# A change to a kernel

A Trainium2 kernel in raw Bass. Each change is traced through the code before it is run; then its result is given, and at the end why.

## The inputs

From the reference program:

~~~python
kernel_name = 'mk_adj_preln_d2_adj_r2_643c5d'
_drawn_inputs = setup_inputs
def setup_inputs(seed: int=0):
    np.random.seed(seed)
    _w = jnp.asarray
    def _rec_inputs():
        import jax
        import jax.numpy as jnp
        _gk = jax.random.key(seed)
        x = -0.000929 + 1 * jax.random.normal(jax.random.fold_in(_gk, 1), (4096, 128), jnp.float32)
        _w = (1.0 + jnp.arange(4096, dtype=jnp.float32)) ** (-0.5)
        _w = _w / _w.mean()
        _pij = jnp.clip(0.00195312 * _w[:, None] * _w[None, :], 0.0, 1.0)
        _a = jax.random.uniform(jax.random.fold_in(_gk, 2), (4096, 4096)) < _pij
        _a = jnp.logical_or(_a, jnp.eye(4096, dtype=bool))
        _af = _a.astype(jnp.float32)
        _af = _af * jax.random.uniform(jax.random.fold_in(_gk, 3), (4096, 4096), jnp.float32, 0.05, 1)
        adj = _af
        return (x, adj)
    x, adj = _rec_inputs()
    def _L0_gnn_setup():
        import jax, jax.numpy as jnp
        import numpy as np
        N, E, D = (4096, 4096, 128)
        key = jax.random.key(seed)
        k1, k2 = jax.random.split(key)
        X = jax.random.normal(k1, (N, D), dtype=jnp.float32)
        H = jax.random.uniform(k2, (N, E), dtype=jnp.float32)
        return {'X': X, 'H': H}
    _L0_gnn_all = _L0_gnn_setup()
    _L0_gnn_in = {k: v for k, v in _L0_gnn_all.items() if k in ()}
    del _L0_gnn_all
    def _L1_gnn_setup():
        import jax, jax.numpy as jnp
        import numpy as np
        N = 8192
        U = 128
        AVG_DEGREE = 32
        key = jax.random.key(seed)
        kx, ka, kw = jax.random.split(key, 3)
        x = jax.random.normal(kx, (N, U), dtype=jnp.float32)
        adj = (jax.random.uniform(ka, (N, N)) < AVG_DEGREE / N).astype(jnp.float32)
        W = jax.random.normal(kw, (U, U), dtype=jnp.float32) * 0.05
        b = jnp.zeros((U,), dtype=jnp.float32)
        return {'x': x, 'adj': adj, 'W': W, 'b': b}
    _L1_gnn_all = _L1_gnn_setup()
    _L1_gnn_in = {k: v for k, v in _L1_gnn_all.items() if k in ('W', 'b')}
    del _L1_gnn_all
    return {'x': x, 'adj': adj, 'L1_gnn_W': _L1_gnn_in['W'], 'L1_gnn_b': _L1_gnn_in['b']}
def setup_inputs(seed=0):
    import zlib
    import numpy as np
    out = dict(_drawn_inputs(seed))
    spreads = {'L1_gnn_b': (0.0, 0.1)}
    factors = {}
    for name, (base, spread) in spreads.items():
        noise = np.random.default_rng([zlib.crc32(name.encode()), seed]).standard_normal(out[name].shape)
        drawn = base * np.exp(spread * noise) if base else spread * noise
        out[name] = jnp.asarray(drawn.astype(out[name].dtype))
    for name, factor in factors.items():
        out[name] = (out[name] * factor).astype(out[name].dtype)
    return out
~~~

## The kernel

This version passes the check below.

~~~python
import concourse.bass as bass
from concourse import mybir
from contextlib import ExitStack
P = 128
N = 4096
NT = N // P
EPS = 1e-5
FLT_MAX = 3.4028234663852886e38
QUARTERS = 4
QC = N // QUARTERS
PAIRS = NT // 2
RAW1 = 5
RISE = 14
RING1 = 5
HEAD = ((0, 4), (4, 16), (16, 32))
WHOLE1 = (0, 1, 4, 7, 10, 13, 15)
WHOLE1_LAST = (0, 1, 4, 7, 10, 12, 13, 14, 15)
WHOLE1_FIRST = (0, 1, 2, 3, 4, 5, 7, 10, 13, 15)
LATE_ROWS = (2, 3, 5)
SPLIT_ROWS = (6, 8, 9, 11, 12, 14) + LATE_ROWS
NODES_AT = (3, 6, 9, 12)
SB = 32
BC = QC // (P // SB)
GROUP = 512
GB = GROUP // SB
GROUPS = N // GROUP
UC = 2
QU = 4
QT = QU * UC
WHOLE3 = (0, 3, 6, 9, 12, 15)
SPLIT3 = tuple(j for j in range(QUARTERS * QU) if j not in WHOLE3)
RAW3 = 4
TURN = 5
RING3 = 3
ORDER = (0, 1, 2, 3, 4, 5, 6, 7, 7, 6, 0, 1, 2, 3, 4, 5)
FIRST = ((0, 0), (0, 1), (0, 2), (1, 0), (1, 1), (1, 2), (0, 3), (1, 3))
PIECES = FIRST + tuple((n, q) for n in range(2, 2 * GROUPS) for q in range(QUARTERS))
SWEEP2 = GROUPS * QUARTERS
UNITS3 = QU * len(PIECES)
EARLY3 = (60, 61, 62, 63)
AHEAD3 = (1, 2)
PIECE0_SP, PIECE0_ACT = (53, 55), (53, 56)
KEPT = range(SWEEP2, SWEEP2 + RAW3)
STORE_AT = (47, 55, 63)
SP_BLOCKS, ACT_BLOCKS = (0, 1), (2, 3)
def build(nc, x_in, adj, w_in, b_in, out):
    f32, f32r = mybir.dt.float32, mybir.dt.float32r
    ALU, ACT = mybir.AluOpType, mybir.ActivationFunctionType
    x_tiles = x_in.rearrange("(t p) d -> p t d", p=P)
    adj_tiles = adj.rearrange("(t p) c -> p t c", p=P)
    adj_blocks = adj.rearrange("(t p) c -> p t c", p=SB)
    nodes = "(q b m c) d -> q b c m d"
    x_nodes = x_in.rearrange(nodes, q=QUARTERS, b=P // SB, m=QT, c=SB)
    out_nodes = out.rearrange(nodes, q=QUARTERS, b=P // SB, m=QT, c=SB)
    ctx = ExitStack()
    with ctx:
        def sb(name, shape, dt=f32, into=ctx):
            return into.enter_context(nc.sbuf_tensor(name, shape, dt))
        def ps(name, shape):
            return ctx.enter_context(nc.psum_tensor(name, shape, f32))
        def sem(name):
            return ctx.enter_context(nc.semaphore(name))
        x = sb("x", [P, NT, P])
        ident = sb("ident", [P, P])
        w = sb("w", [P, P])
        bias = sb("bias", [P, P])
        ones = sb("ones", [P, 2])
        consts = sb("consts", [P, 3])
        f2_hi = sb("f2_hi", [P, UC * len(SPLIT3), P], f32r)
        f2_lo = sb("f2_lo", [P, UC * len(SPLIT3), P], f32r)
        f2_w = sb("f2_w", [P, UC * len(WHOLE3), P])
        stats = sb("stats", [P, 16, 6])
        mv = sb("mv", [P, NT, 2])
        norm = sb("norm", [P, 4, NT])
        deg, inv_deg = sb("deg", [P, QT]), sb("inv_deg", [P, QT])
        sweep1, sweep2 = ExitStack(), ExitStack()
        a_hi = sb("a_hi", [P, RING1, QC], f32r, into=sweep1)
        a_lo = sb("a_lo", [P, RING1, QC], f32r, into=sweep1)
        h_hi = sb("h_hi", [P, 2 * len(SPLIT_ROWS), P], f32r, into=sweep1)
        h_lo = sb("h_lo", [P, 2 * len(SPLIT_ROWS), P], f32r, into=sweep1)
        raw1 = sb("raw1", [P, RAW1, 2, QC], into=sweep1)
        h = sb("h", [P, NT, P], into=sweep1)
        msgT = sb("msgT", [P, QC], into=sweep1)
        degs = sb("degs", [P, QC], into=sweep1)
        u = sb("u", [P, QT, P], into=sweep1)
        sweep1.close()
        raw3 = {n: sb(f"raw3_{n}", [P, GB, BC], into=sweep2) for n in (1, 2)}
        at_hi = sb("at_hi", [P, RING3, UC, GROUP], f32r, into=sweep2)
        at_lo = sb("at_lo", [P, RING3, UC, GROUP], f32r, into=sweep2)
        spare = sb("spare", [P, 512], into=sweep2)
        raw3[3] = sb("raw3_3", [P, GB, BC], into=sweep2)
        f3_hi = sb("f3_hi", [P, UC * len(SPLIT3), P], f32r, into=sweep2)
        f3_lo = sb("f3_lo", [P, UC * len(SPLIT3), P], f32r, into=sweep2)
        f3_w = sb("f3_w", [P, UC * len(WHOLE3), P], into=sweep2)
        nT = sb("nT", [P, 2, QC], into=sweep2)
        zs = sb("zs", [P, 2, QT, P], into=sweep2)
        gap = sb("gap", [P, 5 * 512], into=sweep2)
        raw3[0] = sb("raw3_0", [P, GB, BC], into=sweep2)
        turned = sb("turned", [P, TURN, UC, GROUP], into=sweep2)
        sweep2.close()
        m_ps = ps("m_ps", [P, QC])
        dg = ps("dg", [P, 2, QC])
        tp = ps("tp", [P, 2, 512])
        x_loaded = [sem(f"x_loaded{b}") for b in range(len(HEAD))]
        nodes_loaded = [sem(f"nodes_loaded{q}") for q in range(QUARTERS)]
        w_loaded, b_loaded = sem("w_loaded"), sem("b_loaded")
        consts_set, consts_ready = sem("consts_set"), sem("consts_ready")
        raw1_loaded = [sem(f"raw1_loaded{n}") for n in range(RAW1)]
        mv_ready = sem("mv_ready")
        norm_ready = sem("norm_ready")
        h_ready = sem("h_ready")
        h_lo_ready = sem("h_lo_ready")
        late_rounded = sem("late_rounded")
        hi1_done, lo1_done = sem("hi1_done"), sem("lo1_done")
        deg_added = sem("deg_added")
        degs_ready = sem("degs_ready")
        main1_done, rest1_done = sem("main1_done"), sem("rest1_done")
        half_done = sem("half_done")
        msgT_copied = sem("msgT_copied")
        msg_turned = sem("msg_turned")
        inv_ready = sem("inv_ready")
        u_ready = sem("u_ready")
        relu_done = sem("relu_done")
        h2_ready = sem("h2_ready")
        dve_step, act_step, pool_step = sem("dve_step"), sem("act_step"), sem("pool_step")
        raw3_loaded = [sem(f"raw3_loaded{n}") for n in range(RAW3)]
        t3_done = sem("t3_done")
        hi3_done, lo3_done = sem("hi3_done"), sem("lo3_done")
        main3_done, rest3_done = sem("main3_done"), sem("rest3_done")
        n_copied = sem("n_copied")
        xw_done = sem("xw_done")
        z_ready = sem("z_ready")
        x1_split, x1_ready = sem("x1_split"), sem("x1_ready")
        silu_done = sem("silu_done")
        y_ready = sem("y_ready")
        y_out = [sem("y_out0"), sem("y_out1")]
        block = ctx.enter_context(nc.Block())
        def whole1(v):
            return v % PAIRS in {0: WHOLE1_FIRST, QUARTERS - 1: WHOLE1_LAST}.get(v // PAIRS, WHOLE1)
        splits1 = [v for v in range(QUARTERS * PAIRS) if not whole1(v)]
        def split1(v):
            return splits1.index(v)
        def split_before(v):
            return sum(s < v for s in splits1)
        def whole3(unit):
            return PIECES[unit // QU][1] * QU + unit % QU in WHOLE3
        splits3 = [unit for unit in range(UNITS3) if not whole3(unit)]
        def split3(unit):
            return splits3.index(unit)
        def last_unit(n):
            return max(QU * i + QU - 1 for i in range(len(PIECES)) if PIECES[i][0] == n)
        def first_unit(n):
            return min(QU * i for i in range(len(PIECES)) if PIECES[i][0] == n)
        def piece_loads(i):
            return i // RAW3 + (1 if i < SWEEP2 else 0)
        def pair_of(n):
            return n // 2
        def group_after(unit, later):
            ends = [n for n in range(2 * GROUPS) if last_unit(n) == unit - later]
            return ends[0] if ends else None
        def compact(tiles, kind):
            return UC * kind.index(tiles // UC) + tiles % UC
        def split_tiles(q):
            return sum(UC for j in SPLIT3 if j < q * QU)
        def turned_free(eng, unit):
            back = unit - TURN
            if back >= 0:
                if whole3(back):
                    eng.wait_ge(main3_done, back + 1)
                else:
                    eng.wait_ge(lo3_done, split3(back) + 1)
        def raw3_free(eng, i):
            if i in (1, 2):
                eng.wait_ge(main1_done, splits1[-1] + 1)
                eng.wait_ge(lo1_done, 2 * len(splits1))
                eng.wait_ge(rest1_done, len(splits1))
            elif i == 3:
                eng.wait_ge(main1_done, QUARTERS * PAIRS - 2)
                eng.wait_ge(deg_added, QUARTERS * PAIRS - 2)
            elif i >= RAW3:
                eng.wait_ge(t3_done, QU * (i - RAW3 + 1))
        def load3(eng, i, blocks):
            n, q = PIECES[i]
            rows = slice(ORDER[n] * GB, (ORDER[n] + 1) * GB)
            raw3_free(eng, i)
            for b in blocks:
                eng.dma_start(raw3[i % RAW3][b * SB:(b + 1) * SB],
                              adj_blocks[:, rows, q * QC + b * BC:q * QC + (b + 1) * BC])\
                   .then_inc(raw3_loaded[i % RAW3], 16)
        def parts(r):
            return (0, 1) if r == GROUPS - 1 else (0,)
        def tiles(r, part):
            n = QT // len(parts(r))
            return slice(part * n, (part + 1) * n)
        def store(eng, r, part, blocks):
            q, m = ORDER[2 * r] // 2, tiles(r, part)
            eng.wait_ge(y_ready, r - QUARTERS + part + 1)
            for b in blocks:
                eng.dma_start(out_nodes[q, b][:, m], zs[b * SB:(b + 1) * SB, r % 2, m]).then_inc(y_out[r % 2], 16)
        def turned_nodes(dst, half=None):
            blocks = slice(0, P // SB) if half is None else slice(2 * half, 2 * half + 2)
            return dst.rearrange("p (m b c) -> p b m c", b=P // SB, c=SB)[:, blocks]
        def natural(src):
            return src.rearrange("p (b m c) -> p b m c", m=QT, c=SB)
        @block.sync
        def _(sp):
            def load1(v):
                q, k = v // PAIRS, v % PAIRS
                if v >= RAW1:
                    back = v - RAW1
                    sp.wait_ge(deg_added, back + 1)
                    if whole1(back):
                        sp.wait_ge(main1_done, back + 1)
                    else:
                        sp.wait_ge(lo1_done, 2 * split1(back) + 2)
                sp.dma_start(raw1[:, v % RAW1], adj_tiles[:, 2 * k:2 * k + 2, q * QC:(q + 1) * QC])\
                  .then_inc(raw1_loaded[v % RAW1], 16)
            for b, (lo, hi) in enumerate(HEAD):
                sp.dma_start(h[:, lo:hi], x_tiles[:, lo:hi]).then_inc(x_loaded[b], 16)
                load1(b)
            for v in range(len(HEAD), QUARTERS * PAIRS):
                load1(v)
                if v in PIECE0_SP:
                    load3(sp, 0, SP_BLOCKS[PIECE0_SP.index(v):][:1])
                if v % PAIRS in NODES_AT:
                    q, b = v // PAIRS, NODES_AT.index(v % PAIRS)
                    sp.dma_start(x[b * SB:(b + 1) * SB, q * QT:(q + 1) * QT], x_nodes[q, b])\
                      .then_inc(nodes_loaded[q], 16)
            for i in range(1, len(PIECES)):
                if i not in KEPT:
                    load3(sp, i, SP_BLOCKS)
                if i in STORE_AT:
                    store(sp, GROUPS // 2 + STORE_AT.index(i), 0, range(P // SB))
            for part in parts(GROUPS - 1):
                store(sp, GROUPS - 1, part, SP_BLOCKS)
            for r in (0, 1):
                sp.wait_ge(y_out[r], 16 * (P // SB) * sum(len(parts(n)) for n in range(QUARTERS + r, GROUPS, 2)))
        @block.tensor
        def _(pe):
            def main1(v, half):
                q, k = v // PAIRS, v % PAIRS
                cols = slice(half * 512, (half + 1) * 512)
                acc = m_ps[:, cols]
                if half == 0:
                    pe.wait_ge(raw1_loaded[v % RAW1], 16 * (v // RAW1 + 1))
                    if whole1(v):
                        pe.wait_ge(h_ready, 2 * k + 2)
                    else:
                        pe.wait_ge(h_lo_ready, SPLIT_ROWS.index(k) + 1)
                if k == 0 and q > 0:
                    pe.wait_ge(msgT_copied, 2 * (q - 1) + half + 1)
                for i in range(2):
                    first = k == 0 and i == 0
                    if whole1(v):
                        last = k == PAIRS - 1 and i == 1 and whole1(v - 1)
                        mm = pe.matmul(acc, h[:, 2 * k + i], raw1[:, v % RAW1, i, cols], start=first, stop=last)
                    else:
                        r, s = 2 * SPLIT_ROWS.index(k) + i, 2 * split1(v) + i
                        if half == 0:
                            pe.wait_ge(hi1_done, s + 1)
                        pe.matmul(acc, h_hi[:, r], a_hi[:, s % RING1, cols], start=first, stop=False)
                        mm = pe.matmul(acc, h_lo[:, r], a_hi[:, s % RING1, cols], start=False, stop=False)
                if half == 1:
                    mm.then_inc(main1_done, 1)
                elif k == PAIRS - 1 and whole1(v - 1):
                    mm.then_inc(half_done, 1)
            def rest1(v, half):
                k = v % PAIRS
                cols = slice(half * 512, (half + 1) * 512)
                for i in range(2):
                    r, s = 2 * SPLIT_ROWS.index(k) + i, 2 * split1(v) + i
                    if half == 0:
                        pe.wait_ge(lo1_done, s + 1)
                    mm = pe.matmul(m_ps[:, cols], h_hi[:, r], a_lo[:, s % RING1, cols], start=False,
                                   stop=k == PAIRS - 2 and i == 1)
                if half == 0 and k == PAIRS - 2:
                    mm.then_inc(half_done, 1)
                if half == 1:
                    mm.then_inc(rest1_done, 1)
            def pair1(v):
                before = v % PAIRS > 0 and not whole1(v - 1)
                if v % PAIRS == PAIRS - 1:
                    for half in range(2):
                        main1(v, half)
                        if before:
                            rest1(v - 1, half)
                else:
                    main1(v, 0)
                    main1(v, 1)
                    if before:
                        rest1(v - 1, 0)
                        rest1(v - 1, 1)
            def turn_message(q, part):
                if part == 0:
                    pe.wait_ge(degs_ready, q + 1)
                    pe.wait_ge(u_ready, 2 * q)
                    for m in range(QT):
                        mm = pe.matmul(tp[:, 1, m:m + 1], degs[:, m * P:(m + 1) * P],
                                       ones[:, 0:1], start=True, stop=True)
                    mm.then_inc(msg_turned, 1)
                    pe.wait_ge(msgT_copied, 2 * q + 2)
                else:
                    pe.wait_ge(inv_ready, q + 1)
                for m in range(QT // 2):
                    t = part * (QT // 2) + m
                    mm = pe.transpose(tp[:, part, m * P:(m + 1) * P], msgT[:, t * P:(t + 1) * P], ident[:, :])
                mm.then_inc(msg_turned, 1)
            def main3(unit):
                n, q = PIECES[unit // QU]
                j = q * QU + unit % QU
                f_hi, f_lo, f_w = (f2_hi, f2_lo, f2_w) if n < GROUPS else (f3_hi, f3_lo, f3_w)
                acc = dg[:, 0, (n % 2) * 512:(n % 2 + 1) * 512]
                first = unit == first_unit(n)
                if first and n < 2:
                    pe.wait_ge(degs_ready, QUARTERS)
                elif first:
                    pe.wait_ge(n_copied, n - 1)
                if n == 0 and unit % QU == 0:
                    pe.wait_ge(h2_ready, q + 1)
                if n == GROUPS and unit % QU == 0:
                    pe.wait_ge(x1_ready, q + 1)
                if whole3(unit):
                    pe.wait_ge(t3_done, unit + 1)
                    for c in range(UC):
                        mm = pe.matmul(acc, f_w[:, UC * WHOLE3.index(j) + c], turned[:, unit % TURN, c],
                                       start=first and c == 0, stop=False)
                else:
                    s, r = split3(unit) % RING3, UC * SPLIT3.index(j)
                    pe.wait_ge(hi3_done, split3(unit) + 1)
                    for c in range(UC):
                        pe.matmul(acc, f_hi[:, r + c], at_hi[:, s, c], start=first and c == 0, stop=False)
                        mm = pe.matmul(acc, f_lo[:, r + c], at_hi[:, s, c], start=False, stop=False)
                mm.then_inc(main3_done, 1)
            def rest3(unit):
                n, q = PIECES[unit // QU]
                s, r = split3(unit) % RING3, UC * SPLIT3.index(q * QU + unit % QU)
                f_hi = f2_hi if n < GROUPS else f3_hi
                pe.wait_ge(lo3_done, split3(unit) + 1)
                for c in range(UC):
                    mm = pe.matmul(dg[:, 0, (n % 2) * 512:(n % 2 + 1) * 512], f_hi[:, r + c], at_lo[:, s, c],
                                   start=False, stop=unit + 1 == last_unit(n) and c == UC - 1)
                mm.then_inc(rest3_done, 1)
            def xw(r):
                pe.wait_ge(n_copied, 2 * r + 2)
                pe.wait_ge(z_ready, r)
                for part in parts(r):
                    for m in range(QT)[tiles(r, part)]:
                        mm = pe.matmul(m_ps[:, m * P:(m + 1) * P], nT[:, r % 2, m * P:(m + 1) * P], w[:, :],
                                       start=True, stop=True)
                    mm.then_inc(xw_done, 1)
            pe.wait_ge(consts_ready, 1)
            for _ in range(RISE):
                pe.matmul(tp[:, 0, 0:P], ident[:, :], ident[:, :], start=True, stop=True)
            for v in range(QUARTERS * PAIRS):
                pair1(v)
                if v >= PAIRS and v % PAIRS == 2:
                    turn_message(v // PAIRS - 1, 0)
                if v >= PAIRS and v % PAIRS == 9:
                    turn_message(v // PAIRS - 1, 1)
            pe.wait_ge(w_loaded, 16)
            for unit in range(UNITS3):
                main3(unit)
                if unit > 0 and not whole3(unit - 1):
                    rest3(unit - 1)
                if unit == 1:
                    turn_message(QUARTERS - 1, 0)
                if unit == 7:
                    turn_message(QUARTERS - 1, 1)
                ended = group_after(unit, 4)
                if ended is not None and ended % 2 == 1:
                    xw(pair_of(ended))
            xw(GROUPS - 1)
        @block.scalar
        def _(act):
            act.dma_start(w[:, :], w_in).then_inc(w_loaded, 16)
            act.dma_start(bias[:, :], b_in.rearrange("(a d) -> a d", a=1).to_broadcast([P, P])).then_inc(b_loaded, 16)
            def relu(dst, src, t):
                return act.activation(dst, src, ACT.Relu, bias=norm[:, 3, t:t + 1], scale=norm[:, 2, t:t + 1])
            def norm_rows(k):
                for b in range(len(HEAD)):
                    if HEAD[b][0] == 2 * k:
                        act.wait_ge(norm_ready, b + 1)
                for t in (2 * k, 2 * k + 1):
                    if k in splits1:
                        relu(h_hi[:, 2 * SPLIT_ROWS.index(k) + t % 2], h[:, t], t)
                    relu(h[:, t], h[:, t], t).then_inc(h_ready, 1)
            def round_late(k):
                r = 2 * SPLIT_ROWS.index(k)
                act.wait_ge(h_ready, 2 * k + 2)
                act.activation(h_hi[:, r:r + 2], h[:, 2 * k:2 * k + 2], ACT.Copy).then_inc(late_rounded, 1)
            def hi1(v):
                act.wait_ge(raw1_loaded[v % RAW1], 16 * (v // RAW1 + 1))
                for i in range(2):
                    s = 2 * split1(v) + i
                    if s >= RING1:
                        act.wait_ge(main1_done, splits1[(s - RING1) // 2] + 1)
                        act.wait_ge(lo1_done, s - RING1 + 1)
                    act.activation(a_hi[:, s % RING1], raw1[:, v % RAW1, i], ACT.Copy).then_inc(hi1_done, 1)
            def copy_message(q):
                act.wait_ge(msg_turned, 3 * q)
                act.wait_ge(half_done, q + 1)
                act.activation(turned_nodes(msgT[:, :], 0), natural(m_ps[:, 0:512]), ACT.Copy).then_inc(msgT_copied, 1)
                act.wait_ge(main1_done, (q + 1) * PAIRS)
                act.wait_ge(rest1_done, split_before((q + 1) * PAIRS))
                act.activation(turned_nodes(msgT[:, :], 1), natural(m_ps[:, 512:1024]), ACT.Copy).then_inc(msgT_copied, 1)
            def relu2(q):
                act.wait_ge(norm_ready, len(HEAD) + q + 1)
                act.wait_ge(h2_ready, q)
                for m in range(QT):
                    t = q * QT + m
                    if t // UC in SPLIT3:
                        relu(f2_hi[:, compact(t, SPLIT3)], x[:, t], t)
                        ins = relu(u[:, compact(t, SPLIT3) - split_tiles(q)], x[:, t], t)
                    else:
                        ins = relu(f2_w[:, compact(t, WHOLE3)], x[:, t], t)
                ins.then_inc(relu_done, 1)
            def hi3(unit):
                s = split3(unit)
                act.wait_ge(t3_done, unit + 1)
                if s == 0:
                    act.wait_ge(main1_done, splits1[-1] + 1)
                    act.wait_ge(rest1_done, len(splits1))
                if s >= RING3:
                    act.wait_ge(main3_done, splits3[s - RING3] + 1)
                    act.wait_ge(lo3_done, s - RING3 + 1)
                act.activation(at_hi[:, s % RING3], turned[:, unit % TURN], ACT.Copy).then_inc(hi3_done, 1)
            def copy_n(n):
                r = pair_of(n)
                act.wait_ge(main3_done, last_unit(n) + 1)
                act.wait_ge(rest3_done, split3(last_unit(n) - 1) + 1)
                act.wait_ge(xw_done, r - 1) if r >= 2 else None
                half = ORDER[n] % 2
                act.activation(turned_nodes(nT[:, r % 2], half),
                               natural(dg[:, 0, (n % 2) * 512:(n % 2 + 1) * 512]), ACT.Copy).then_inc(n_copied, 1)
            def silu(r, part=0):
                z = zs[:, r % 2, tiles(r, part)]
                act.wait_ge(z_ready, r + part + 1)
                act.activation(z, z, ACT.Silu).then_inc(silu_done, 1)
            def x1_hi(r):
                act.wait_ge(silu_done, r + 1)
                for mm in range(QU):
                    j, tiles = r * QU + mm, slice(UC * mm, UC * mm + UC)
                    dst = f3_w if j in WHOLE3 else f3_hi
                    at = UC * (WHOLE3 if j in WHOLE3 else SPLIT3).index(j)
                    ins = act.activation(dst[:, at:at + UC], zs[:, r % 2, tiles], ACT.Copy)
                ins.then_inc(x1_split, 1)
            normed = 0
            for v in splits1:
                while normed < PAIRS and normed < v + 3:
                    norm_rows(normed)
                    normed += 1
                if v == splits1[split_before(PAIRS)]:
                    for late in LATE_ROWS:
                        round_late(late)
                if v >= PAIRS and v == splits1[split_before(v // PAIRS * PAIRS)]:
                    copy_message(v // PAIRS - 1)
                hi1(v)
                if v >= 2 * PAIRS and v == splits1[split_before(v // PAIRS * PAIRS)]:
                    relu2(v // PAIRS - 2)
                if v in PIECE0_ACT:
                    load3(act, 0, ACT_BLOCKS[PIECE0_ACT.index(v):][:1])
            load3(act, 1, ACT_BLOCKS)
            load3(act, 2, ACT_BLOCKS)
            for unit in AHEAD3:
                hi3(unit)
            relu2(QUARTERS - 2)
            copy_message(QUARTERS - 1)
            for unit in range(UNITS3):
                if not whole3(unit) and unit not in AHEAD3:
                    hi3(unit)
                i = unit // QU + RAW3 - 1
                if unit == 1:
                    load3(act, 3, ACT_BLOCKS)
                if unit % QU == 0 and RAW3 <= i < len(PIECES) and i not in KEPT:
                    load3(act, i, ACT_BLOCKS)
                if unit == 17:
                    relu2(QUARTERS - 1)
                ended = group_after(unit, 4)
                if ended is not None:
                    copy_n(ended)
                ended = group_after(unit, 9)
                if ended is not None and ended % 2 == 1:
                    silu(pair_of(ended))
                    if ended < GROUPS:
                        x1_hi(pair_of(ended))
            copy_n(2 * GROUPS - 1)
            for part in parts(GROUPS - 1):
                silu(GROUPS - 1, part)
            for part in parts(GROUPS - 1):
                store(act, GROUPS - 1, part, ACT_BLOCKS)
        @block.vector
        def _(dve):
            count = [0]
            def step(ins):
                count[0] += 1
                ins.then_inc(dve_step, 1)
                dve.wait_ge(dve_step, count[0])
            def statistics(src, tiles, ready):
                dve.wait_ge(mv_ready, ready)
                for n, t in enumerate(tiles):
                    ins = dve.bn_stats(stats[:, n, :], src[:, t])
                step(ins)
                for n, t in enumerate(tiles):
                    ins = dve.bn_aggr(mv[:, t, :], stats[:, n, :])
                return ins
            def head(b):
                dve.wait_ge(x_loaded[b], 16)
                statistics(h, range(*HEAD[b]), b).then_inc(mv_ready, 1)
            def add_degrees(v):
                src = raw1[:, v % RAW1]
                dve.wait_ge(raw1_loaded[v % RAW1], 16 * (v // RAW1 + 1))
                if v % PAIRS == 0:
                    if v > 0:
                        dve.wait_ge(degs_ready, v // PAIRS)
                    dve.tensor_copy(dg[:, :, :], src).then_inc(deg_added, 1)
                else:
                    dve.wait_ge(deg_added, v)
                    dve.tensor_tensor(dg[:, :, :], src, dg[:, :, :], ALU.add).then_inc(deg_added, 1)
            def sum_degrees(q):
                dve.wait_ge(deg_added, (q + 1) * PAIRS)
                dve.wait_ge(msg_turned, 3 * q)
                total = turned_nodes(degs[:, :])
                step(dve.tensor_copy(total, natural(dg[:, 0, :])))
                dve.tensor_tensor(total, natural(dg[:, 1, :]), total, ALU.add).then_inc(degs_ready, 1)
            def invert(q):
                total, inv, finite = (tp[:, 1, n * QT:(n + 1) * QT] for n in range(3))
                clamped = deg[:, :]
                dve.wait_ge(msg_turned, 3 * q + 1)
                step(dve.reciprocal(inv, total))
                step(dve.tensor_scalar(clamped, inv, -FLT_MAX, FLT_MAX, ALU.max, ALU.min))
                step(dve.tensor_tensor(finite, inv, clamped, ALU.is_equal))
                dve.tensor_tensor(inv_deg[:, :], clamped, finite, ALU.mult).then_inc(inv_ready, 1)
            def add_message(q, part):
                dve.wait_ge(msg_turned, 3 * q + 2 + part)
                dve.wait_ge(inv_ready, q + 1)
                if part == 0:
                    dve.wait_ge(nodes_loaded[q], 16 * (P // SB))
                for m in range(QT // 2):
                    k = part * (QT // 2) + m
                    row = x[:, q * QT + k, :]
                    ins = dve.scalar_tensor_tensor(out=row, in0=tp[:, part, m * P:(m + 1) * P],
                                                   scalar=inv_deg[:, k:k + 1], in1=row, op0=ALU.mult, op1=ALU.add)
                ins.then_inc(u_ready, 1)
            def node_statistics(q, part):
                dve.wait_ge(u_ready, 2 * q + part + 1)
                k = q * QT + part * (QT // 2)
                ins = statistics(x, range(k, k + QT // 2), len(HEAD) + q)
                if part == 1:
                    ins.then_inc(mv_ready, 1)
            def turn3(unit):
                i, m = unit // QU, unit % QU * UC
                if unit % QU == 0:
                    dve.wait_ge(raw3_loaded[i % RAW3], 16 * (P // SB) * piece_loads(i))
                turned_free(dve, unit)
                src = raw3[i % RAW3][:, :, m * SB:(m + UC) * SB].rearrange("p t (m c) -> p m t c", c=SB)
                dst = turned[:, unit % TURN].rearrange("p m (t r) -> p m t r", r=SB)
                dve.transpose(dst, src).then_inc(t3_done, 1)
            def add_bias(r, part=0):
                m = tiles(r, part)
                dve.wait_ge(xw_done, r + part + 1)
                if r == 0:
                    dve.wait_ge(b_loaded, 16)
                if 2 <= r < QUARTERS + 2:
                    dve.wait_ge(x1_ready, r - 1)
                elif r >= QUARTERS + 2:
                    dve.wait_ge(y_out[r % 2], 16 * (P // SB))
                dve.tensor_tensor(zs[:, r % 2, m], m_ps[:, :].rearrange("p (t d) -> p t d", d=P)[:, m],
                                  bias[:, :].rearrange("p (a d) -> p a d", a=1)
                                  .to_broadcast([P, QT // len(parts(r)), P]), ALU.add).then_inc(z_ready, 1)
            def residual(r, part=0):
                q, m = ORDER[2 * r] // 2, tiles(r, part)
                y = zs[:, r % 2, m]
                dve.wait_ge(silu_done, r + part + 1)
                dve.tensor_tensor(y, y, x[:, q * QT:(q + 1) * QT][:, m], ALU.add).then_inc(y_ready, 1)
            head(0)
            head(1)
            for v in range(QUARTERS * PAIRS):
                add_degrees(v)
                if v == 0:
                    head(2)
                q, k = v // PAIRS - 1, v % PAIRS
                if q >= 0:
                    if k == 7:
                        invert(q)
                    if k == 8:
                        add_message(q, 0)
                    if k == 9:
                        node_statistics(q, 0)
                    if k == 12:
                        add_message(q, 1)
                    if k == 13:
                        node_statistics(q, 1)
                if k == PAIRS - 1:
                    sum_degrees(q + 1)
                if v in EARLY3:
                    turn3(EARLY3.index(v))
            last = QUARTERS - 1
            for unit in range(len(EARLY3), UNITS3):
                turn3(unit)
                if unit == 7:
                    invert(last)
                if unit == 8:
                    add_message(last, 0)
                if unit == 9:
                    node_statistics(last, 0)
                if unit == 12:
                    add_message(last, 1)
                if unit == 13:
                    node_statistics(last, 1)
                ended = group_after(unit, 9)
                if ended is not None and ended % 2 == 1:
                    add_bias(pair_of(ended))
                ended = group_after(unit, 14)
                if ended is not None and ended % 2 == 1 and ended >= GROUPS:
                    residual(pair_of(ended))
            for part in parts(GROUPS - 1):
                add_bias(GROUPS - 1, part)
            for part in parts(GROUPS - 1):
                residual(GROUPS - 1, part)
        @block.gpsimd
        def _(pool):
            for n, value in enumerate((EPS, -1.0, -0.5)):
                pool.memset(consts[:, n:n + 1], value)
            pool.memset(ones[:, :], 1.0)
            pool.memset(ident[:, :], 0.0).then_inc(consts_set, 1)
            pool.wait_ge(consts_set, 1)
            pool.affine_select(out=ident[:, :], in_=ident[:, :], compare_op=ALU.not_equal, fill=1.0,
                               base=0, pattern=[[-1, P]], channel_multiplier=1).then_inc(consts_ready, 1)
            def scale_shift(lo, hi, n):
                eps, minus, power = (consts[:, m:m + 1].to_broadcast([P, hi - lo]) for m in range(3))
                pool.wait_ge(mv_ready, n + 1)
                pool.tensor_tensor(norm[:, 0, lo:hi], mv[:, lo:hi, 1], eps, ALU.add)
                pool.tensor_tensor(norm[:, 1, lo:hi], mv[:, lo:hi, 0], minus, ALU.mult).then_inc(pool_step, 1)
                pool.wait_ge(pool_step, 2 * n + 1)
                pool.tensor_tensor(norm[:, 2, lo:hi], norm[:, 0, lo:hi], power, ALU.pow).then_inc(pool_step, 1)
                pool.wait_ge(pool_step, 2 * n + 2)
                pool.tensor_tensor(norm[:, 3, lo:hi], norm[:, 1, lo:hi], norm[:, 2, lo:hi], ALU.mult)\
                    .then_inc(norm_ready, 1)
            def lo_h(k):
                r = 2 * SPLIT_ROWS.index(k)
                pool.wait_ge(h_ready, 2 * k + 2)
                if k in LATE_ROWS:
                    pool.wait_ge(late_rounded, LATE_ROWS.index(k) + 1)
                pool.tensor_tensor(h_lo[:, r:r + 2], h[:, 2 * k:2 * k + 2], h_hi[:, r:r + 2].bitcast(f32),
                                   ALU.subtract).then_inc(h_lo_ready, 1)
            def lo1(v):
                for i in range(2):
                    s = 2 * split1(v) + i
                    pool.wait_ge(hi1_done, s + 1)
                    if s >= RING1:
                        pool.wait_ge(rest1_done, (s - RING1) // 2 + 1)
                    pool.tensor_tensor(a_lo[:, s % RING1], raw1[:, v % RAW1, i], a_hi[:, s % RING1].bitcast(f32),
                                       ALU.subtract).then_inc(lo1_done, 1)
            def lo_h2(q):
                tiles = slice(split_tiles(q), split_tiles(q + 1))
                pool.wait_ge(relu_done, q + 1)
                pool.tensor_tensor(f2_lo[:, tiles], u[:, 0:split_tiles(q + 1) - split_tiles(q)],
                                   f2_hi[:, tiles].bitcast(f32), ALU.subtract).then_inc(h2_ready, 1)
            def lo3(unit):
                s = split3(unit)
                pool.wait_ge(hi3_done, s + 1)
                if s >= RING3:
                    pool.wait_ge(rest3_done, s - RING3 + 1)
                pool.tensor_tensor(at_lo[:, s % RING3], turned[:, unit % TURN], at_hi[:, s % RING3].bitcast(f32),
                                   ALU.subtract).then_inc(lo3_done, 1)
            def lo_x1(r):
                pool.wait_ge(x1_split, r + 1)
                split = [mm for mm in range(QU) if r * QU + mm in SPLIT3]
                for mm in split:
                    at = UC * SPLIT3.index(r * QU + mm)
                    ins = pool.tensor_tensor(f3_lo[:, at:at + UC], zs[:, r % 2, UC * mm:UC * mm + UC],
                                             f3_hi[:, at:at + UC].bitcast(f32), ALU.subtract)
                ins.then_inc(x1_ready, 1)
            for b, (lo, hi) in enumerate(HEAD):
                scale_shift(lo, hi, b)
            for v in splits1:
                q, k = v // PAIRS, v % PAIRS
                if q == 0:
                    lo_h(k)
                if v == splits1[split_before(PAIRS)]:
                    for late in LATE_ROWS:
                        lo_h(late)
                lo1(v)
                if q >= 1 and k == 14:
                    scale_shift((q - 1) * QT, q * QT, len(HEAD) + q - 1)
                if q >= 2 and k == 3:
                    lo_h2(q - 2)
            scale_shift((QUARTERS - 2) * QT, (QUARTERS - 1) * QT, len(HEAD) + QUARTERS - 2)
            for unit in AHEAD3:
                lo3(unit)
            lo_h2(QUARTERS - 2)
            for unit in range(UNITS3):
                if not whole3(unit) and unit not in AHEAD3:
                    lo3(unit)
                if unit == 15:
                    scale_shift((QUARTERS - 1) * QT, NT, len(HEAD) + QUARTERS - 1)
                if unit == 18:
                    lo_h2(QUARTERS - 1)
                ended = group_after(unit, 10)
                if ended is not None and ended % 2 == 1 and ended < GROUPS:
                    lo_x1(pair_of(ended))
_INS = ["x", "adj", "L1_gnn_W", "L1_gnn_b"]
def kernel(**inputs):
    import numpy as _np
    import concourse.bacc as _bacc
    from concourse import mybir as _mybir
    from concourse.bass_utils import run_bass_kernel_spmd as _run
    nc = _bacc.Bacc("TRN2", target_bir_lowering=False, num_devices=1)
    arrays, args = {}, []
    for name in _INS:
        a = _np.ascontiguousarray(inputs[name])
        arrays[f"in_{name}_dram"] = a
        args.append(nc.dram_tensor(f"in_{name}_dram", a.shape, _mybir.dt.from_np(a.dtype), kind="ExternalInput").ap())
    args.append(nc.dram_tensor("out_dram", (N, P), _mybir.dt.float32, kind="ExternalOutput").ap())
    build(nc, *args)
    r = _run(nc, [arrays], core_ids=[0])
    return r.results[0]["out_dram"]
~~~

## The check

Each version is built for the chip and then run in the instruction-level simulator with its race detector on. The run must end, and the outputs must be finite and agree with the reference within bounds. A version can fail by a data race, a semaphore race, a deadlock, NaN or inf, wrong values, a read of memory that it has not written, or a refusal by the build. The simulator fills memory that was never written with NaN and refuses most reads of bytes that still belong to an earlier tile.

## Change 1, to the kernel above

~~~diff
--- before.py
+++ after.py
@@ -27,11 +27,13 @@
 UC = 2
 QU = 4
 QT = QU * UC
-WHOLE3 = (0, 3, 6, 9, 12, 15)
+WHOLE3 = (0, 5, 10, 15)
+DVE_EVEN, DVE_ODD = (3, 13), (3, 8, 13)
+DVE_LAG = 3
 SPLIT3 = tuple(j for j in range(QUARTERS * QU) if j not in WHOLE3)
 RAW3 = 4
 TURN = 5
-RING3 = 3
+RING3 = 4
 ORDER = (0, 1, 2, 3, 4, 5, 6, 7, 7, 6, 0, 1, 2, 3, 4, 5)
 FIRST = ((0, 0), (0, 1), (0, 2), (1, 0), (1, 1), (1, 2), (0, 3), (1, 3))
 PIECES = FIRST + tuple((n, q) for n in range(2, 2 * GROUPS) for q in range(QUARTERS))
@@ -62,8 +64,6 @@
             return ctx.enter_context(nc.semaphore(name))
         x = sb("x", [P, NT, P])
         ident = sb("ident", [P, P])
-        w = sb("w", [P, P])
-        bias = sb("bias", [P, P])
         ones = sb("ones", [P, 2])
         consts = sb("consts", [P, 3])
         f2_hi = sb("f2_hi", [P, UC * len(SPLIT3), P], f32r)
@@ -87,14 +87,15 @@
         raw3 = {n: sb(f"raw3_{n}", [P, GB, BC], into=sweep2) for n in (1, 2)}
         at_hi = sb("at_hi", [P, RING3, UC, GROUP], f32r, into=sweep2)
         at_lo = sb("at_lo", [P, RING3, UC, GROUP], f32r, into=sweep2)
-        spare = sb("spare", [P, 512], into=sweep2)
-        raw3[3] = sb("raw3_3", [P, GB, BC], into=sweep2)
         f3_hi = sb("f3_hi", [P, UC * len(SPLIT3), P], f32r, into=sweep2)
         f3_lo = sb("f3_lo", [P, UC * len(SPLIT3), P], f32r, into=sweep2)
+        w = sb("w", [P, P], into=sweep2)
+        bias = sb("bias", [P, P], into=sweep2)
+        spare = sb("spare", [P, 256], into=sweep2)
+        raw3[3] = sb("raw3_3", [P, GB, BC], into=sweep2)
         f3_w = sb("f3_w", [P, UC * len(WHOLE3), P], into=sweep2)
         nT = sb("nT", [P, 2, QC], into=sweep2)
         zs = sb("zs", [P, 2, QT, P], into=sweep2)
-        gap = sb("gap", [P, 5 * 512], into=sweep2)
         raw3[0] = sb("raw3_0", [P, GB, BC], into=sweep2)
         turned = sb("turned", [P, TURN, UC, GROUP], into=sweep2)
         sweep2.close()
@@ -125,7 +126,8 @@
         dve_step, act_step, pool_step = sem("dve_step"), sem("act_step"), sem("pool_step")
         raw3_loaded = [sem(f"raw3_loaded{n}") for n in range(RAW3)]
         t3_done = sem("t3_done")
-        hi3_done, lo3_done = sem("hi3_done"), sem("lo3_done")
+        hi3_done = sem("hi3_done")
+        lo3_pool, lo3_dve = sem("lo3_pool"), sem("lo3_dve")
         main3_done, rest3_done = sem("main3_done"), sem("rest3_done")
         n_copied = sem("n_copied")
         xw_done = sem("xw_done")
@@ -147,6 +149,26 @@
         splits3 = [unit for unit in range(UNITS3) if not whole3(unit)]
         def split3(unit):
             return splits3.index(unit)
+        def by_dve(unit):
+            n, q = PIECES[unit // QU]
+            return q * QU + unit % QU in (DVE_ODD if n % 2 else DVE_EVEN)
+        def wait_lo3(eng, unit):
+            mine = [s for s in splits3 if by_dve(s) == by_dve(unit)]
+            eng.wait_ge(lo3_dve if by_dve(unit) else lo3_pool, mine.index(unit) + 1)
+        def lo3(eng, unit):
+            s = split3(unit)
+            eng.wait_ge(hi3_done, s + 1)
+            if s == RING3 - 1:
+                eng.wait_ge(main1_done, QUARTERS * PAIRS - 3)
+                eng.wait_ge(deg_added, QUARTERS * PAIRS - 3)
+            if s >= RING3:
+                eng.wait_ge(rest3_done, s - RING3 + 1)
+            return eng.tensor_tensor(at_lo[:, s % RING3], turned_tile(unit), at_hi[:, s % RING3].bitcast(f32),
+                                     ALU.subtract)
+        def turned_tile(unit):
+            if by_dve(unit):
+                return dg[:, 1, :].rearrange("p (m r) -> p m r", m=UC)
+            return turned[:, unit % TURN]
         def last_unit(n):
             return max(QU * i + QU - 1 for i in range(len(PIECES)) if PIECES[i][0] == n)
         def first_unit(n):
@@ -164,19 +186,25 @@
             return sum(UC for j in SPLIT3 if j < q * QU)
         def turned_free(eng, unit):
             back = unit - TURN
-            if back >= 0:
+            if by_dve(unit):
+                earlier = [s for s in splits3 if by_dve(s) and s < unit]
+                if earlier:
+                    wait_lo3(eng, earlier[-1])
+                else:
+                    eng.wait_ge(degs_ready, QUARTERS)
+            elif back >= 0:
                 if whole3(back):
                     eng.wait_ge(main3_done, back + 1)
                 else:
-                    eng.wait_ge(lo3_done, split3(back) + 1)
+                    wait_lo3(eng, back)
         def raw3_free(eng, i):
             if i in (1, 2):
                 eng.wait_ge(main1_done, splits1[-1] + 1)
                 eng.wait_ge(lo1_done, 2 * len(splits1))
                 eng.wait_ge(rest1_done, len(splits1))
             elif i == 3:
-                eng.wait_ge(main1_done, QUARTERS * PAIRS - 2)
-                eng.wait_ge(deg_added, QUARTERS * PAIRS - 2)
+                eng.wait_ge(main1_done, QUARTERS * PAIRS - 4)
+                eng.wait_ge(deg_added, QUARTERS * PAIRS - 4)
             elif i >= RAW3:
                 eng.wait_ge(t3_done, QU * (i - RAW3 + 1))
         def load3(eng, i, blocks):
@@ -335,7 +363,7 @@
                 n, q = PIECES[unit // QU]
                 s, r = split3(unit) % RING3, UC * SPLIT3.index(q * QU + unit % QU)
                 f_hi = f2_hi if n < GROUPS else f3_hi
-                pe.wait_ge(lo3_done, split3(unit) + 1)
+                wait_lo3(pe, unit)
                 for c in range(UC):
                     mm = pe.matmul(dg[:, 0, (n % 2) * 512:(n % 2 + 1) * 512], f_hi[:, r + c], at_lo[:, s, c],
                                    start=False, stop=unit + 1 == last_unit(n) and c == UC - 1)
@@ -343,6 +371,8 @@
             def xw(r):
                 pe.wait_ge(n_copied, 2 * r + 2)
                 pe.wait_ge(z_ready, r)
+                if r == 0:
+                    pe.wait_ge(w_loaded, 16)
                 for part in parts(r):
                     for m in range(QT)[tiles(r, part)]:
                         mm = pe.matmul(m_ps[:, m * P:(m + 1) * P], nT[:, r % 2, m * P:(m + 1) * P], w[:, :],
@@ -357,7 +387,6 @@
                     turn_message(v // PAIRS - 1, 0)
                 if v >= PAIRS and v % PAIRS == 9:
                     turn_message(v // PAIRS - 1, 1)
-            pe.wait_ge(w_loaded, 16)
             for unit in range(UNITS3):
                 main3(unit)
                 if unit > 0 and not whole3(unit - 1):
@@ -372,8 +401,6 @@
             xw(GROUPS - 1)
         @block.scalar
         def _(act):
-            act.dma_start(w[:, :], w_in).then_inc(w_loaded, 16)
-            act.dma_start(bias[:, :], b_in.rearrange("(a d) -> a d", a=1).to_broadcast([P, P])).then_inc(b_loaded, 16)
             def relu(dst, src, t):
                 return act.activation(dst, src, ACT.Relu, bias=norm[:, 3, t:t + 1], scale=norm[:, 2, t:t + 1])
             def norm_rows(k):
@@ -422,8 +449,8 @@
                     act.wait_ge(rest1_done, len(splits1))
                 if s >= RING3:
                     act.wait_ge(main3_done, splits3[s - RING3] + 1)
-                    act.wait_ge(lo3_done, s - RING3 + 1)
-                act.activation(at_hi[:, s % RING3], turned[:, unit % TURN], ACT.Copy).then_inc(hi3_done, 1)
+                    wait_lo3(act, splits3[s - RING3])
+                act.activation(at_hi[:, s % RING3], turned_tile(unit), ACT.Copy).then_inc(hi3_done, 1)
             def copy_n(n):
                 r = pair_of(n)
                 act.wait_ge(main3_done, last_unit(n) + 1)
@@ -473,6 +500,10 @@
                     load3(act, 3, ACT_BLOCKS)
                 if unit % QU == 0 and RAW3 <= i < len(PIECES) and i not in KEPT:
                     load3(act, i, ACT_BLOCKS)
+                if unit == 7:
+                    act.dma_start(w[:, :], w_in).then_inc(w_loaded, 16)
+                    act.dma_start(bias[:, :], b_in.rearrange("(a d) -> a d", a=1).to_broadcast([P, P]))\
+                       .then_inc(b_loaded, 16)
                 if unit == 17:
                     relu2(QUARTERS - 1)
                 ended = group_after(unit, 4)
@@ -553,7 +584,7 @@
                     dve.wait_ge(raw3_loaded[i % RAW3], 16 * (P // SB) * piece_loads(i))
                 turned_free(dve, unit)
                 src = raw3[i % RAW3][:, :, m * SB:(m + UC) * SB].rearrange("p t (m c) -> p m t c", c=SB)
-                dst = turned[:, unit % TURN].rearrange("p m (t r) -> p m t r", r=SB)
+                dst = turned_tile(unit).rearrange("p m (t r) -> p m t r", r=SB)
                 dve.transpose(dst, src).then_inc(t3_done, 1)
             def add_bias(r, part=0):
                 m = tiles(r, part)
@@ -607,6 +638,8 @@
                     add_message(last, 1)
                 if unit == 13:
                     node_statistics(last, 1)
+                if by_dve(unit - DVE_LAG):
+                    lo3(dve, unit - DVE_LAG).then_inc(lo3_dve, 1)
                 ended = group_after(unit, 9)
                 if ended is not None and ended % 2 == 1:
                     add_bias(pair_of(ended))
@@ -656,13 +689,6 @@
                 pool.wait_ge(relu_done, q + 1)
                 pool.tensor_tensor(f2_lo[:, tiles], u[:, 0:split_tiles(q + 1) - split_tiles(q)],
                                    f2_hi[:, tiles].bitcast(f32), ALU.subtract).then_inc(h2_ready, 1)
-            def lo3(unit):
-                s = split3(unit)
-                pool.wait_ge(hi3_done, s + 1)
-                if s >= RING3:
-                    pool.wait_ge(rest3_done, s - RING3 + 1)
-                pool.tensor_tensor(at_lo[:, s % RING3], turned[:, unit % TURN], at_hi[:, s % RING3].bitcast(f32),
-                                   ALU.subtract).then_inc(lo3_done, 1)
             def lo_x1(r):
                 pool.wait_ge(x1_split, r + 1)
                 split = [mm for mm in range(QU) if r * QU + mm in SPLIT3]
@@ -687,11 +713,11 @@
                     lo_h2(q - 2)
             scale_shift((QUARTERS - 2) * QT, (QUARTERS - 1) * QT, len(HEAD) + QUARTERS - 2)
             for unit in AHEAD3:
-                lo3(unit)
+                lo3(pool, unit).then_inc(lo3_pool, 1)
             lo_h2(QUARTERS - 2)
             for unit in range(UNITS3):
-                if not whole3(unit) and unit not in AHEAD3:
-                    lo3(unit)
+                if not whole3(unit) and not by_dve(unit) and unit not in AHEAD3:
+                    lo3(pool, unit).then_inc(lo3_pool, 1)
                 if unit == 15:
                     scale_shift((QUARTERS - 1) * QT, NT, len(HEAD) + QUARTERS - 1)
                 if unit == 18:
~~~

### Trace

1. The diff, in order.
- Constants: `WHOLE3` becomes `(0, 5, 10, 15)`, `RING3` becomes 4, and `DVE_EVEN`, `DVE_ODD` and `DVE_LAG = 3` are new.
- Allocation: `w` and `bias` move into `sweep2`, `spare` is halved, `gap` goes, and `raw3_3`, `f3_*`, `nT` and `at_*` change address.
- Semaphores: `lo3_done` is replaced by `lo3_pool` and `lo3_dve`.
- Helpers: `by_dve`, `wait_lo3`, a shared `lo3`, and `turned_tile` (PSUM `dg[:, 1]` for the units that VectorE subtracts).
- `turned_free` gets a new branch; `raw3_free` for piece 3 waits for 60 where it waited for 62.
- PE: `rest3` uses `wait_lo3`, and the `w_loaded` wait moves into `xw(0)`.
- ACT: `w` and `bias` are loaded at unit 7, and `hi3` reads `turned_tile`.
- DVE: `turn3` writes `turned_tile`, and the loop issues `lo3(dve, unit - DVE_LAG)`.
- Pool: its `lo3` calls skip `by_dve` units.

2. Space, in bytes per partition. Persistent: x 16384, ident 512, ones 8, consts 12, f2_hi and f2_lo 12288 each, f2_w 4096, stats 384, mv 256, norm 512, deg and inv_deg 64. That is 46804. Sweep2 in KiB: 16+16+16+16+12+12+0.5+0.5+1+16+4+8+8+16+20 = 162, or 165888 bytes. The total is 212692 against the about 208 KiB that the Trainium skill's SBUF page gives as usable. Rounding `ones` and `consts` up to 32 bytes adds 44. It fits.

3. Overlays, in KiB from the sweep base. Sweep1: a_hi 0-20, a_lo 20-40, h_hi 40-49, h_lo 49-58, raw1 58-98, h 98-114, msgT 114-118, degs 118-122, u 122-126. Sweep2: raw3_1 0-16, raw3_2 16-32, at_hi 32-48, at_lo 48-64, f3_hi 64-76, f3_lo 76-88, w and bias 88-89, spare 89-90, raw3_3 90-106, f3_w 106-110, nT 110-118, zs 118-126.
- Question: is raw3_3 loaded over live raw1 slot 4 (90-98, last v = 59)? Counts of 60 on `main1_done` and `deg_added` cover v = 59. Pool's `lo1(59)` is covered by `lo1_done`, on which `load3(1)` waited earlier on each issuing queue. Overlaid h tiles 0 to 15 belong to k up to 7, used before v = 59.
- w and bias lie in raw1 slot 3 (82-90, last v = 63). The ACT load at unit 7 follows `copy_message(3)`, which waits `main1_done` 64, and `hi3(7)`, whose `t3_done` 8 comes from DVE after its last degree add.

4. at_lo slots are 48-52, 52-56, 56-60 and 60-64. Slot 2 touches raw1 slot 0 (58-66, last v = 60), while the explicit wait is only at s = 3. Is s = 2 unprotected? s = 2 is unit 3, with j = 3, done by DVE at loop unit 6. At unit 5 DVE ran `turned_free` with back 0, a whole unit, and waited `main3_done` 1, which PE reaches after all of pass 1. DVE itself made the degree reads and waited for `deg_added` 64 in `sum_degrees(3)`. Protected. s = 3 is unit 4 on Pool and takes waits of 61, covering v = 60.

5. `dg[:, 1]` is two PSUM banks, separate from the `dg[:, 0]` banks that PE writes. The first use is turn3(3) at v = 63, after `sum_degrees(3)` and a wait on `degs_ready` 4. Later uses wait for the preceding DVE lo3, which itself waited for `hi3_done`; so ACT has finished reading. Elements are 4 bytes, and Pool never reads this tile. The DVE subtract has one PSUM input, as the Trainium skill's PSUM page requires. That skill's VectorE page lists its transpose as going to SBUF, and it does not say that a PSUM destination is refused.

6. The `turned` ring: when `back` is a DVE unit it did not occupy the slot, so the older occupant is `unit - 10`. A middle trip is j = 8 with n even: back is j = 3, and the occupant is j = 14 of n-1, which is three splits before j = 3. lo3 of j = 3 waits only for the rest3 four splits back. Is j = 14 therefore uncovered? One unit earlier, j = 7 waited on `lo3_pool` for j = 2, a later Pool count than j = 14. Covered. For j = 2 after j = 13 of an even group, the occupant is j = 8, four splits back, covered by the rest3 wait inside lo3.

7. First trips of the DVE subtract: the loop is `for unit in range(len(EARLY3), UNITS3)`, with `if by_dve(unit - DVE_LAG)`. Unit 6 issues lo3(3). Units 25 and 29 (n0 j13, n1 j13) get theirs at 28 and 32. Lo3(25) precedes turn3(29) in the queue, so the single PSUM tile is not awaited by its own later instruction. `DVE_EVEN` and `DVE_ODD` are disjoint from `WHOLE3`, so `split3` finds each index.

8. The last trips. `PIECES` has 8 + 14*4 = 64 entries, so `UNITS3` is 256 and units run 0 to 255. The last piece is (15, 3), units 252 to 255, j 12 to 15. Unit 253 has j = 13 and n = 15 odd, so `by_dve(253)` is true through `DVE_ODD`. Its subtract needs loop unit 253 + 3 = 256. The loop ends at 255, where `unit - DVE_LAG` is 252, j = 12, false.
Is it issued elsewhere? After the loop, DVE has only `add_bias` and `residual` for the last group. Pool's loop has `not by_dve(unit)`, and `AHEAD3` is (1, 2). No instruction performs lo3(253).

9. Its waiters. PE at unit 254 runs `main3(254)`, then `rest3(253)`, since 253 is not whole. `wait_lo3(pe, 253)` waits on `lo3_dve` for the full number of DVE units. Every other DVE unit posts one increment, so the semaphore stops one short. PE stays there: `main3(255)` and `rest3(254)` never run. ACT's `copy_n(15)` waits `main3_done` 256, `xw(7)` never runs, and DVE waits in `add_bias(7)` for ever. SP then waits for the last `y_ready`.

10. Rank: the missing subtract of unit 253 is independent of timing. No earlier race was found in the overlays, the PSUM tile or the ring, and the build fits, by little. The PSUM transpose destination leaves a small chance of a refusal. The forecast is that the run stops with PE waiting on `lo3_dve` near the end of the second sweep.

Verdict before the run: it deadlocks (chance of passing: 3 in 100).

### Result

The version deadlocked.

~~~text
DeadlockException: Deadlock detected!
simulate(): machine quiescent with 21 timeline(s) still parked — deadlock:
  Core 0: PE is stuck at I-3134 (Matmult, kernel.py:368): lo3_dve (Sem144) is 39 and must be >= 40. Everything found on this core that adds to it has run; DVE I-5716 (TensorTensor, kernel.py:166) is the last in program order.
  Core 0: PL is stuck at I-6491 (EventSemaphore, just after kernel.py:166): barrier_Pool_Activation_PE_DVE_SP_gather (Sem96) is 0 and must be >= 4. ACT I-6482 (Drain, just after kernel.py:227) would add 1, but comes 9 instructions after I-4542, where ACT is stuck; 3 more instructions would add to it.
  Core 0: SP is stuck at I-453 (DMACopy, kernel.py:227): y_ready (Sem153) is 3 and must be >= 4. DVE I-5733 (TensorTensor, kernel.py:605) would add 1, but comes 4 instructions after I-5727, where DVE is stuck; 1 more instruction woul
~~~

## Trying a fix

Step 8 found this fault: unit 253 needs DVE loop unit 256. There are 16 + 24 = 40 units in `by_dve`, so `lo3_dve` ends at 39 while PE's Matmult needs 40. A repair must issue that subtract once after the loop, before `add_bias(GROUPS - 1, part)`.

~~~diff
--- before.py
+++ after.py
@@ -647,4 +647,7 @@
                 if ended is not None and ended % 2 == 1 and ended >= GROUPS:
                     residual(pair_of(ended))
+            for unit in range(UNITS3 - DVE_LAG, UNITS3):
+                if by_dve(unit):
+                    lo3(dve, unit).then_inc(lo3_dve, 1)
             for part in parts(GROUPS - 1):
                 add_bias(GROUPS - 1, part)
~~~

The added range is 253 to 255 and holds one DVE unit, 253, so `lo3_dve` reaches 40 and none is issued twice. Its waits are on `hi3(253)` and on `rest3(248)`, neither of which needs a later DVE instruction. `rest3(253)`, `copy_n(15)` and `xw(7)` can then follow. No space changes. The remaining risk is a value error or a race in the tail; the ring, overlays and PSUM tile were already exercised up to that point. Chance of passing: 93 in 100.

The patched version passed the check.

The run confirms that issuing the subtract of unit 253 ends the run with accepted values; the patched version was not run on a chip. The patch cures the fault and gives up no part of the change. The try's "after the loop" is too narrow: the call could also stand in loop unit 255, after `turn3(255)`. Only a place after `turn3(253)` and before `add_bias(GROUPS - 1, part)` is required.

## Why change 1 failed

The deciding rule comes from the code: a wait needs as many issued increments as it counts, and a loop that serves its units with a lag leaves those of the last lag to be served elsewhere. The earlier kernel had every non-whole unit subtracted on Pool, in the loop step of its own unit or, for the two units of `AHEAD3`, before the loop, so no unit was left over. A chip would hang too (not run), since the increment is absent from the program.

The trace in hindsight. The forecast was right, by the real cause: step 8 decided it, and step 9 followed it to the PE wait. A false detail is in step 9: "SP then waits for the last `y_ready`". SP is stuck in the first part's store, which asks for 4, while the residuals of r = 4 to 7 give 5 increments in all because group 7 has two parts. Step 6 is also too general in giving the older occupant as `unit - 10`: at j = 2 after an odd group other than group 1, j = 13, 8 and 3 of that group are all DVE units, so the occupant is `unit - 20`, j = 14 of the group before that one, whose subtract is long done. The patched version passed, so the open doubts about space, the overlays, the `turned` ring and a transpose into PSUM are settled for the build and the simulator only.

To carry over. When a change delays work inside a loop by a fixed lag, check the last lag's worth of units against the selecting condition, and count the semaphore's issued increments against the largest wait on it.
